# Gated graph network layers followed by top-one expert-routed feed-forward

A Trainium2 kernel in raw Bass, and a series of changes to it. Each change is traced through the code, then its result is given.

The kernel runs UN units of a gated recurrent graph network, then gates every token to one of E experts, scatters token rows into `sorted_rows` by expert, and runs the expert layer over slots of 128 rows. Each engine has its own instruction stream, and its steps are staggered so that TensorE, ScalarE, VectorE and GpSimd work on different units or groups at one time. TensorE writes eight PSUM banks (`pR` to `pX`) that are reused from phase to phase; `pF` carries the token ranks and also `TAB`, the slot tables that tell where each slot's rows and weights lie. Only counting semaphores order the engines: each producer raises a count, and each reader, or the next writer of the same buffer, waits for it. The sync queue loads sorted rows into a ring of six buffers, and GpSimd scatters the finished rows to the output by token number.

## The inputs

The reference program's inputs, by name, type and shape:

~~~text
x: float32 [64, 128, 128]
adj: int32 [64, 128, 128]
L0_gnn_weight: float32 [3, 128, 128]
L0_gnn_w_ih: float32 [384, 128]
L0_gnn_w_hh: float32 [384, 128]
L0_gnn_b_ih: float32 [384]
L0_gnn_b_hh: float32 [384]
L0_ffn_W1: float32 [128, 512]
L0_ffn_b1: float32 [512]
L0_ffn_Wg: float32 [512, 8]
L0_ffn_bg: float32 [8]
L0_ffn_Wd: float32 [8, 512, 128]
L0_ffn_bd: float32 [8, 128]
~~~

## The kernel

This version passes the check below. Parts that the changes do not touch are left out, as marked.

~~~python
import concourse.bass as bass
from concourse import mybir
from contextlib import ExitStack
fp32 = mybir.dt.float32
f32r = mybir.dt.float32r
bf16 = mybir.dt.bfloat16
i32 = mybir.dt.int32
u32 = mybir.dt.uint32
ALU = mybir.AluOpType
ACT = mybir.ActivationFunctionType
AX = mybir.AxisListType
P = 128
GR = 4
NT = GR * P
LAYERS = 3
QUAD = 4
UNITS = QUAD * LAYERS
def build(nc, x, adj, W, w_ih, w_hh, b_ih, b_hh, W1, b1, Wg, bg, Wd, bd, out):
    GRAPHS = x.shape[0]
    GROUPS = GRAPHS // GR
    QUADS = GROUPS // QUAD
    TOK = GRAPHS * P
    HID = W1.shape[1]
    KC = HID // P
    CT = P // KC
    E = Wd.shape[0]
    EPS = 1e-5
    REGION = TOK + P
    ROW = P + 4
    MEAN, RSTD, PROB, TOKEN = P, P + 1, P + 2, P + 3
    SLOTS = (TOK + E * (P - 1)) // P
    SGROUPS = -(-SLOTS // GR)
    FINE = SGROUPS - 3
    RING = 6
    NOBODY = 1 << 20
    EARLY = 8
    ACT_ROWS = 3
    EARLY_SG = (EARLY * GR - E + 1) // GR
    EARLY_SLOTS = EARLY_SG * GR
    LATE_SLOTS = SLOTS - EARLY_SLOTS
    h_out = out.rearrange("a n c -> (a n) c")
    sorted_rows = nc.dram_tensor("sorted_rows", ((E + 1) * REGION, ROW), fp32).ap()
    ctx = ExitStack()
    with ctx:
        def sb(name, shape, dt=fp32):
            return ctx.enter_context(nc.sbuf_tensor(name, shape, dt))
        def sem(name):
            return ctx.enter_context(nc.semaphore(name))
# ... lines 49 to 69 left out
        A = sb("A", [P, QUAD, NT], f32r)
# ... lines 71 to 112 left out
        HT = adj_f[:, 0:2 * KC * NT].rearrange("p (b k n) -> p b k n", b=2, k=KC)
# ... lines 114 to 116 left out
        yb = r_sb[:, :, :].rearrange("p b (s c) -> p b s c", s=GR)
        yo = cand[:, :, :].rearrange("p b (s c) -> p b s c", s=GR)
        bank = [ctx.enter_context(nc.psum_tensor(f"bank{i}", [P, NT], fp32)) for i in range(8)]
        pR, pZ, pGH, pGI, pAG, pT, pF, pX = bank
        WF = (pGI, pF, pX)
        LG = (pX, pAG)
        RANKED = EARLY + 2
        TAB = pF[0:1, P:4 * P]
        hh_in, ih_in, wl_in = sem("hh_in"), sem("ih_in"), sem("wl_in")
        ffn_in = sem("ffn_in")
        padded = sem("padded")
        b_in = sem("b_in")
        x_in, adj_in = [sem("x_in"), sem("x_in_odd")], [sem("adj_in"), sem("adj_in_odd")]
        passed = sem("passed")
# ... lines 131 to 157 left out
        e_out = [e_out, sem("e_out_odd")]
        e_in = [e_in] + [sem(f"e_in{n}") for n in range(1, RING)]
        def hold(eng, s, value):
            if not isinstance(value, int) or value > 0:
                eng.wait_ge(s, value)
        def places(engine, row, sg, top):
            _, found = nc.values_load_multi_w_load_instructions(
                row[0:1, sg * GR:sg * GR + slots(sg)], engines=(engine,), min_val=0, max_val=top,
                skip_runtime_bounds_check_because="VectorE clamps each entry of the tables to this range")
            return found
        def settle(eng):
            eng.sem_inc(passed, 1)
        UN = UNITS * QUADS
        KINDS = {"all": (0, 1, 2), "first": (0,), "later": (1, 2), "inner": (0, 1), "last": (2,)}
        def layer(u):
            return (u % UNITS) // QUAD
        def exists(u):
            return 0 <= u < UN
        def first(u):
            return exists(u) and layer(u) == 0
        def made(kind, u):
            return sum(1 for v in range(u + 1) if layer(v) in KINDS[kind])
        def group(u):
            return (u // UNITS) * QUAD + u % QUAD
        def graph0(u):
            return group(u) * GR
        def ahead(s):
            return (3, 3, 2, 1, 3) if s < 3 else (9, 8, 5, 2, 2)
        STATS, SCALE, NORMAL, SPLIT, EDGES = range(5)
        EARLY_STATS = GROUPS - QUAD
        GATE_STATS = 3 + UNITS
        def before_gate(g):
            return GATE_STATS + (g // QUAD) * UNITS + (g % QUAD) * 2
        FIRST_STEPS = 3
        RETIRE = (6, 12)
        DVE_LOW = (0, 2)
        ACT_UNITS = 2
        FFN_WEIGHTS = UN - 9
        GATE_ROWS = UN - 7
        def landed(n, ways):
            return (n // ways + 1) * (GR * 16)
        def inside(s, n):
            return 0 <= s < n
        FFN_LOADS = 16 * 6
        def slots(sg):
            return min(GR, SLOTS - sg * GR)
        def cols(sg):
            return slots(sg) * P
        def sent(half):
            return sum(slots(sg) for sg in range(SGROUPS) if sg % 2 == half)
        block = ctx.enter_context(nc.Block())
        @block.sync
        def _(sp):
            xv = x.rearrange("g n c -> n g c")
            av = adj.rearrange("g s t -> s g t")
            def load_x(g):
                sp.dma_start(xres[:, g * GR:(g + 1) * GR, :], xv[:, g * GR:(g + 1) * GR, :]).then_inc(x_in[g % 2], 16)
            def load_adj(g):
                sp.dma_start(adj_i[:, g * GR:(g + 1) * GR, :], av[:, g * GR:(g + 1) * GR, :]).then_inc(adj_in[g % 2], 16)
            load_x(0)
            sp.dma_start(wraw[:, 3:6, :], w_hh.rearrange("(g p) e -> p g e", p=P)).then_inc(hh_in, 16)
            load_adj(0)
            for g in range(1, GROUPS):
                if g >= 2:
                    sp.wait_ge(x_in[g % 2], g // 2 * 16)
                    sp.wait_ge(adj_in[g % 2], g // 2 * 16)
                load_x(g)
                load_adj(g)
            sp.dma_start(w1raw[:], W1[:, :]).then_inc(ffn_in, 16)
            sp.dma_start(wd_sb[:].rearrange("p (e k c) -> p e k c", e=E, k=KC),
                         Wd.rearrange("e (k p) c -> p e k c", p=P)).then_inc(ffn_in, 16)
            sp.wait_ge(padded, 1)
            sp.dma_start(wg_sb[:, :, 0:E], Wg.rearrange("(k p) e -> p k e", p=P)).then_inc(ffn_in, 16)
            sp.dma_start(b1c[:], b1.rearrange("(k p) -> p k", p=P), allow_slow_non_contiguous=True).then_inc(ffn_in, 16)
            sp.dma_start(bd_bc[:], bd.rearrange("e c -> (e c)").partition_broadcast(P)).then_inc(ffn_in, 16)
            sp.dma_start(bg_bc[:], bg.partition_broadcast(P)).then_inc(ffn_in, 16)
            sp.wait_ge(c_gp, 8)
            sp.dma_start(sorted_rows[E * REGION:E * REGION + P, :], padrow[:]).then_inc(pad_ok, 16)
            def in_four(block):
                return block.rearrange("(p a) r -> a p r", a=4)
            def load_rows(sg):
                start = places(mybir.EngineType.SP, row_tab, sg, E * REGION)
                if sg >= RING:
                    sp.wait_ge(e_yo, (sg - RING + 1) * GR)
                for j in range(slots(sg)):
                    sp.dma_start(rows[:, sg % RING, j, :], in_four(sorted_rows[bass.ds(start[j], P), :])).then_inc(
                        e_in[sg % RING], 16)
            sp.wait_ge(tab_ok, 1)
            sp.wait_ge(g_early, EARLY * GR * 16)
            for sg in range(RING):
                load_rows(sg)
            sp.wait_ge(t_ends, 1)
            for e in range(E):
                end = sp.value_load(pad_tab[0:1, e:e + 1], min_val=e * REGION, max_val=e * REGION + TOK)
                sp.dma_start(sorted_rows[bass.ds(end, P), :], padrow[:]).then_inc(pad_ok, 16)
            for sg in range(RING, EARLY_SG):
                load_rows(sg)
            sp.wait_ge(tab_ok, 2)
            sp.wait_ge(g_late, (GROUPS - EARLY) * GR * 16)
            sp.wait_ge(pad_ok, (E + 1) * 16)
            for sg in range(EARLY_SG, SGROUPS):
                load_rows(sg)
            sp.wait_ge(e_out[0], sent(0) * 16)
            sp.wait_ge(e_out[1], sent(1) * 16)
        @block.gpsimd
        def _(pool):
            nc.gpsimd.memset(ident[:], 0.0).then_inc(c_id, 1)
            nc.gpsimd.memset(ones[:], 1.0).then_inc(c_msk, 1)
            nc.gpsimd.memset(wg_sb[:], 0.0).then_inc(padded, 1)
# ... lines 267 to 280 left out
            nc.gpsimd.memset(padrow[:, TOKEN:ROW], float(NOBODY)).then_inc(c_gp, 1)
            pool.wait_ge(c_gp, 8)
            nc.gpsimd.memset(used[:, E:E + 1], 0.0).then_inc(t_zero, 1)
            def first_rows_low(u):
                hold(pool, x0hi_ok, made("first", u))
                nc.gpsimd.tensor_tensor(hn_lo[:, u % 2, :], xn[:, u % QUAD, :],
                                        hn_hi[:, u % 2, :].bitcast(fp32), ALU.subtract).then_inc(x0lo_ok, 1)
            def old_state(u):
                g, b = u % QUAD, u % 2
                hold(pool, n_ok, made("all", u))
                nc.gpsimd.tensor_tensor(diff[:, b, :], hT[:, g, :], n_sb[:, b, :], ALU.subtract).then_inc(diff_ok, 1)
                hold(pool, diff_ok, made("all", u))
                nc.gpsimd.tensor_tensor(diff[:, b, :], z_sb[:, g, :], diff[:, b, :], ALU.mult).then_inc(zd_ok, 1)
            def first_step(s):
                if s == 0:
                    first_rows_low(1)
                    row_scale(2)
                if s == 1:
                    row_scale(3)
                    old_state(0)
                if s == 2:
                    first_rows_low(3)
                    old_state(1)
                    state_low(0)
            def state_low(u):
                hold(pool, hthi_ok, made("inner", u))
                nc.gpsimd.tensor_tensor(hT_lo[:, u % QUAD, :], hT[:, u % QUAD, :], hT_hi[:, u % QUAD, :].bitcast(fp32),
                                        ALU.subtract).then_inc(htlo_ok, 1)
            def step_gnn(s):
                if first(s + 1):
                    first_rows_low(s + 1)
                if exists(s - 1):
                    old_state(s - 1)
                u = s + ahead(s)[SCALE]
                if first(u):
                    row_scale(u)
                u = s - 2
                if exists(u) and layer(u) < LAYERS - 1:
                    state_low(u)
                if s in (2 * UNITS, 3 * UNITS, 4 * UNITS):
                    row_scales(s // UNITS - 2)
            def row_scale(u):
                var = mv[:, u % QUAD, :, 1]
                hold(pool, mv_ok, made("first", u))
                nc.gpsimd.tensor_scalar(var, var, EPS, None, ALU.add).then_inc(var_ok, 1)
                if u >= ACT_UNITS:
                    nc.gpsimd.tensor_scalar(shift_by[:, u % QUAD, :], mv[:, u % QUAD, :, 0], -1.0, None,
                                            ALU.mult).then_inc(shift_ok, 1)
                hold(pool, var_ok, made("first", u))
                nc.gpsimd.tensor_tensor(var, var, half[:, 0:GR], ALU.pow).then_inc(rstd_ok, 1)
                if u >= ACT_UNITS:
                    pool.wait_ge(shift_ok, 2 * (made("first", u) - ACT_UNITS) - 1)
                    pool.wait_ge(rstd_ok, made("first", u))
                    nc.gpsimd.tensor_tensor(shift_by[:, u % QUAD, :], shift_by[:, u % QUAD, :], var,
                                            ALU.mult).then_inc(shift_ok, 1)
            def row_scales(batch):
# ... lines 337 to 341 left out
                which = slice(batch * QUAD * GR, (batch + 1) * QUAD * GR)
                nc.gpsimd.tensor_scalar(gshift[:, which], xrow[:, which, MEAN], -1.0, None, ALU.mult).then_inc(g_shift, 1)
                pool.wait_ge(g_rstd, batch + 1)
                pool.wait_ge(g_shift, 2 * batch + 1)
                nc.gpsimd.tensor_tensor(gshift[:, which], gshift[:, which], var, ALU.mult).then_inc(g_shift, 1)
            def gate_step(s):
                g = s - 3
                if s == 3:
                    row_scales(QUADS - 1)
                if inside(g, GROUPS):
                    if g == 0:
                        pool.wait_ge(g_tok, 1)
                    pool.wait_ge(g_prob, g + 1)
                    pool.wait_ge(g_pos, g + 1)
                    settle(pool)
                    for j in range(GR):
                        nc.gpsimd.indirect_dma_start(
                            out=sorted_rows, out_offset=bass.IndirectOffsetOnAxis(ap=pos[:, g, j:j + 1], axis=0),
                            in_=xrow[:, g * GR + j, :], in_offset=None).then_inc(g_early if g < EARLY else g_late, 16)
            def step(s):
                if inside(s - 1, SGROUPS):
                    b = (s - 1) % 2
                    pool.wait_ge(e_home, s)
                    for j in range(slots(s - 1)):
                        if s - 1 >= FINE:
                            pool.wait_ge(e_yo, (s - 1) * GR + j + 1)
                            settle(pool)
                        elif j == 0:
                            pool.wait_ge(e_yo, s * GR)
                            settle(pool)
                        nc.gpsimd.indirect_dma_start(
                            out=h_out, out_offset=bass.IndirectOffsetOnAxis(
                                ap=home[:, s - 1, j:j + 1], axis=0),
                            in_=yo[:, b, j, :], in_offset=None, bounds_check=TOK - 1, oob_is_err=False).then_inc(e_out[b], 16)
            row_scale(0)
            row_scale(1)
# ... lines 378 to 388 left out
        def _(pe):
# ... lines 390 to 397 left out
            def fused(l):
                nc.tensor.matmul(WF[l][:, 0:3 * P], wT[:, 3 + l, :], wT[:, 0:3, :].rearrange("p g e -> p (g e)"),
                                 start=True, stop=True).then_inc(wf_ps, 1)
# ... lines 401 to 409 left out
                    last = nc.tensor.transpose(pT[:, j * P:(j + 1) * P], src[:, u % QUAD, j * P:(j + 1) * P], ident[:])
                last.then_inc(t_ps, 1)
            def neighbours(u):
                if layer(u) == 0:
                    hold(pe, adj_ok, made("first", u))
                    hold(pe, x0hi_ok, made("first", u))
                    if u in DVE_LOW:
                        pe.wait_ge(x0lo_first, DVE_LOW.index(u) + 1)
                    else:
                        pe.wait_ge(x0lo_ok, made("first", u) - sum(v < u for v in DVE_LOW))
                else:
                    hold(pe, hnhi_ok, made("later", u))
                    hold(pe, hnlo_ok, made("later", u))
                for j in range(GR):
                    c = slice(j * P, (j + 1) * P)
                    nc.tensor.matmul(pAG[:, c], hn_hi[:, u % 2, c], A[:, u % QUAD, c], start=True, stop=False)
                    last = nc.tensor.matmul(pAG[:, c], hn_lo[:, u % 2, c], A[:, u % QUAD, c], start=False, stop=True)
                last.then_inc(ag_ps, 1)
            def rehearse(count):
                for _ in range(count):
                    nc.tensor.matmul(pAG[:], blank[:, 0:P], blank[:], start=True, stop=True)
            def opening():
                pe.wait_ge(blank_ok, 1)
                rehearse(11)
                pe.wait_ge(c_id, 2)
                pe.wait_ge(hh_in, 16)
                weight_turned(1, pZ, hh_tr)
                pe.wait_ge(ih_in, 16)
                weight_turned(0, pR, ih_tr)
                pe.wait_ge(wl_in, 16)
                weight_turned(2, pGH, wl_tr)
                rehearse(4)
                unit_turned(0)
                pe.wait_ge(wt_sb, 2)
                fused(0)
                neighbours(0)
                pe.wait_ge(whi_done, 1)
                pe.wait_ge(wlo_done, 1)
# ... lines 448 to 494 left out
                if exists(u):
                    neighbours(u)
            def turned(g):
                pe.wait_ge(g_xn_act, g + 1)
                if g >= ACT_ROWS:
                    pe.wait_ge(g_xn, g - ACT_ROWS + 1)
                hold(pe, g_xlo, g)
                for j in range(GR):
                    last = nc.tensor.transpose(pT[:, j * P:(j + 1) * P], xn[:, g % 4, j * P:(j + 1) * P], ident[:])
                last.then_inc(g_t, 1)
            HB = (pR, pZ, pGH, pGI)
            def hidden(xb, chunks, done, n=NT):
                for k in chunks:
                    w = slice(k * P, (k + 1) * P)
                    three(HB[k][:, 0:n], w1_hi[:, w], w1_lo[:, w], hT_hi[:, xb, 0:n], hT_lo[:, xb, 0:n],
                          start=True, stop=True).then_inc(done, 1)
            def gate_step(s):
                if inside(s + 1, GROUPS):
                    turned(s + 1)
                if s == EARLY + 4:
                    table(1)
                if s + 1 == GROUPS:
                    hold(pe, g_xlo, GROUPS)
                    turned_rows(0)
                if s == GROUPS:
                    rows_ready(0)
                    pe.wait_ge(g_h, GROUPS * KC - 2)
                    hidden(0, (0, 1), e_w1)
                    turned_rows(1)
                if inside(s, GROUPS):
                    if s == 0:
                        pe.wait_ge(w1_hi_done, 1)
                        pe.wait_ge(w1_lo_done, 1)
                        for read in (r_ok, z_ok, rhn_ok, cand_ok):
                            pe.wait_ge(read, UN)
                    pe.wait_ge(g_xhi, s + 1)
                    pe.wait_ge(g_xlo, s + 1)
                    hold(pe, g_h, s * KC - 2)
                    hidden(s % 2, (0, 1), g_w1)
                if inside(s - 1, GROUPS):
                    if s == 1:
                        pe.wait_ge(ffn_in, FFN_LOADS)
                    pe.wait_ge(g_h, s * KC)
                    hold(pe, g_lgT, s - 2)
                    for k in range(KC):
                        quarter = HT[:, (s - 1) % 2, k, :].rearrange("p (g q t) -> p q g t", g=GR, q=P // CT)
                        for q in range(P // CT):
                            last = nc.tensor.matmul(LG[(s - 1) % 2][q * CT:(q + 1) * CT, 0:P], wg_sb[:, k, :], quarter[:, q, :, :],
                                                    start=(k == 0), stop=(k == KC - 1), tile_position=(0, q * CT))
                    last.then_inc(g_lg, 1)
                if inside(s, GROUPS):
                    hold(pe, g_h, s * KC)
                    hidden(s % 2, (2, 3), g_w1)
                if s == GROUPS:
                    pe.wait_ge(g_h, GROUPS * KC)
                    hidden(0, (2, 3), e_w1)
                if inside(s - 2, GROUPS):
                    b = (s - 2) % 2
                    if s == 2:
                        pe.wait_ge(c_msk, 3)
                        pe.wait_ge(x1_ok, GROUPS)
                    pe.wait_ge(g_oh, s - 1)
                    hold(pe, g_pos, s - 2)
                    if s == EARLY + 4:
                        pe.wait_ge(tab_ok, 1)
                    nc.tensor.matmul(pF[:, 0:(GR + 1) * E], before[:], oh[:, b, :, :].rearrange("p g e -> p (g e)"),
                                     start=True, stop=False)
                    for j in range(1, GR + 1):
                        last = nc.tensor.matmul(pF[:, j * E:(GR + 1) * E], ones[:],
                                                oh[:, b, 0:GR + 1 - j, :].rearrange("p g e -> p (g e)"),
                                                start=False, stop=(j == GR))
                    last.then_inc(g_rk, 1)
            def table(n):
                pe.wait_ge(t_made, n * 3)
                hold(pe, tab_ok, n - 1)
                if n == 1:
                    pe.wait_ge(g_pos, RANKED)
                for k in range(3):
                    last = nc.tensor.matmul(TAB[:, k * P:(k + 1) * P], tab[:, k:k + 1], ident[:],
                                            start=True, stop=True)
                last.then_inc(tab_ps, 1)
            def rows_ready(sg):
                pe.wait_ge(e_xhi, sg + 1)
                pe.wait_ge(e_xlo, sg + 1)
                hold(pe, e_h, sg * KC)
            def turned_rows(sg):
                pe.wait_ge(e_xn, sg * GR + slots(sg))
                for j in range(slots(sg)):
                    last = nc.tensor.transpose(pT[:, j * P:(j + 1) * P], xn[:, sg % 2, j * P:(j + 1) * P], ident[:])
                last.then_inc(e_t, 1)
            held = []
            def weights_at(sg):
                if sg == 0:
                    pe.wait_ge(tab_ok, 1)
                if sg == EARLY_SG:
                    pe.wait_ge(tab_ok, 2)
                return places(mybir.EngineType.PE, wd_tab, sg, (E - 1) * KC * P)
            def expert(sg, j, o, at):
                for k in range(KC):
                    last = nc.tensor.matmul(o, HT[:, sg % 2, k, j * P:(j + 1) * P], wd_sb[:, bass.ds(at + k * P, P)],
                                            start=(k == 0), stop=(k == KC - 1))
                return last
            def slot_alone(sg, j, at):
                n = sg * GR + j
                k = n - FINE * GR
                hold(pe, e_yb, n - 2 if k >= 3 else (0, (FINE - 1) * GR, FINE * GR)[k])
                expert(sg, j, YB[(n - FINE * GR) % 3][:, 0:P], at[j]).then_inc(e_y, 1)
            YB = (pF, pAG, pX)
            def step(s):
                if inside(s, SGROUPS):
                    rows_ready(s)
                    hidden(s % 2, (0, 1), e_w1)
                    at = weights_at(s - 1)
                    hidden(s % 2, (2, 3), e_w1)
                    if s == SGROUPS - 2:
                        held.append(weights_at(s))
                if inside(s + 1, SGROUPS):
                    turned_rows(s + 1)
                if inside(s - 1, SGROUPS):
                    o = (pX, pAG)[(s - 1) % 2]
                    if s - 1 < 2:
                        pe.wait_ge(g_lgT, GROUPS - 1 + (s - 1))
                    pe.wait_ge(e_h, s * KC)
                    if s - 1 < FINE:
                        hold(pe, e_yb, (s - 2) * GR)
                        for j in range(GR):
                            last = expert(s - 1, j, o[:, j * P:(j + 1) * P], at[j])
                        last.then_inc(e_y, GR)
                    else:
                        for j in range(GR):
                            slot_alone(s - 1, j, at)
# ... lines 626 to 640 left out
            opening()
            for s in range(UN):
                step_gnn(s)
            for s in range(3):
                step_gnn(UN + s)
                gate_step(s)
            for s in range(3, GROUPS + 1):
                gate_step(s)
            step(1)
            gate_step(GROUPS + 1)
            step(2)
            table(2)
            for s in range(3, SGROUPS - 1):
# ... lines 654 to 656 left out
        def _(act):
# ... lines 658 to 664 left out
            def opening():
                act.wait_ge(blank_ok, 1)
                nc.scalar.activation(wake[:], blank[:, 0:1], ACT.Sigmoid)
                act.wait_ge(hh_tr, 1)
                nc.scalar.activation(whh_hi[:], pZ[:, 0:3 * P], ACT.Copy).then_inc(whi_done, 1)
                act.wait_ge(ih_tr, 1)
                nc.scalar.activation(wT[:, 0:3, :].rearrange("p g e -> p (g e)"), pR[:, 0:3 * P], ACT.Copy).then_inc(wt_sb, 1)
                act.wait_ge(wl_tr, 1)
                nc.scalar.activation(wT[:, 3:6, :].rearrange("p g e -> p (g e)"), pGH[:, 0:3 * P], ACT.Copy).then_inc(wt_sb, 1)
                rows_high(0)
                act.wait_ge(t_ps, 1)
                nc.scalar.activation(hT_hi[:, 0, :], pT[:], ACT.Copy).then_inc(h0hi_ok, 1)
                fused_high(0)
                act.wait_ge(h0lo_ok, 1)
                nc.scalar.activation(hT[:, 0, :], pT[:], ACT.Copy).then_inc(h0_ok, 1)
# ... lines 680 to 702 left out
            def reset(u):
                hold(act, r_ps, made("all", u))
                nc.scalar.activation(r_sb[:, u % 2, :], pR[:], ACT.Sigmoid, bias=bsum[:, 0:1]).then_inc(r_ok, 1)
# ... lines 706 to 765 left out
            HB = (pR, pZ, pGH, pGI)
            def gate_step(s):
                if s > 0 and inside(s + 1, GROUPS):
                    turned_high(s + 1)
                if s + 1 == GROUPS:
                    expert_high(0)
                if s == GROUPS:
                    gelus(0, 0, (0, 1), e_w1, e_h)
                    expert_high(1)
                if inside(s, GROUPS):
                    hold(act, g_lg, s - 1)
                    gelus(s % 2, s, (0, 1), g_w1, g_h)
                if s == 0:
                    turned_high(1)
                    new_state(UN - 1)
                if inside(s + 3, GROUPS):
                    gate_rows(s + 3, 0)
                if inside(s - 2, GROUPS):
                    b = (s - 2) % 2
                    act.wait_ge(g_sh, s - 1)
                    hold(act, g_prob, s - 3)
                    nc.scalar.activation(th[:, b, :, :], sh[:, b, :, :], ACT.Tanh, scale=0.5).then_inc(g_th, 1)
                if inside(s, GROUPS):
                    gelus(s % 2, s, (2, 3), g_w1, g_h)
                if s == GROUPS:
                    gelus(0, 0, (2, 3), e_w1, e_h)
# ... lines 792 to 795 left out
            def step(s):
                hold(act, e_y, (s - 1) * GR)
                gelus(s % 2, s, range(KC), e_w1, e_h, cols(s))
                if inside(s + 1, SGROUPS):
                    expert_high(s + 1)
# ... lines 801 to 808 left out
        def _(dve):
# ... lines 810 to 813 left out
            def row_stats(u, part):
                dve.wait_ge(x_in[group(u) % 2], (group(u) // 2 + 1) * 16)
                for j in part:
                    last = nc.vector.bn_stats(stats[:, u % QUAD, j, :], xres[:, graph0(u) + j, :])
                if part[-1] == GR - 1:
                    last.then_inc(bn_ok, 1)
            def row_moments(u):
                dve.wait_ge(bn_ok, made("first", u))
                for j in range(GR):
                    last = nc.vector.bn_aggr(mv[:, u % QUAD, j, :], stats[:, u % QUAD, j, :])
                last.then_inc(mv_ok, 1)
# ... lines 825 to 827 left out
            def gate_stats(g, j):
                return nc.vector.bn_stats(gstats[:, g % 2, j, :], xres[:, g * GR + j, :])
# ... lines 830 to 835 left out
            def gate_moments(g):
                dve.wait_ge(g_bn, g + 1)
                for j in range(GR):
                    last = nc.vector.bn_aggr(xrow[:, g * GR + j, MEAN:PROB], gstats[:, g % 2, j, :])
                last.then_inc(g_mv, 1)
# ... lines 841 to 844 left out
            def turned_low(g):
                dve.wait_ge(g_xhi, g + 1)
                tt(hT_lo[:, g % 2, :], pT[:], hT_hi[:, g % 2, :].bitcast(fp32), ALU.subtract).then_inc(g_xlo, 1)
            def adjacency(u):
                dve.wait_ge(adj_in[group(u) % 2], (group(u) // 2 + 1) * 16)
                ts(A[:, u % QUAD, :].rearrange("p (g n) -> p g n", g=GR),
                   adj_i[:, graph0(u):graph0(u) + GR, :], 0, None, ALU.not_equal).then_inc(adj_ok, 1)
            def first_rows_low(u):
                dve.wait_ge(h0hi_ok, made("first", u))
                tt(hT_lo[:, u % QUAD, :], pT[:], hT_hi[:, u % QUAD, :].bitcast(fp32), ALU.subtract).then_inc(h0lo_ok, 1)
            def fused_low(l):
                dve.wait_ge(whi_done, l + 2)
                tt(wf_lo[:, l, :], WF[l][:, 0:3 * P], wf_hi[:, l, :].bitcast(fp32), ALU.subtract).then_inc(wlo_done, 1)
            def rows_low_early(u):
                dve.wait_ge(x0hi_ok, made("first", u))
                tt(hn_lo[:, u % 2, :], xn[:, u % QUAD, :], hn_hi[:, u % 2, :].bitcast(fp32), ALU.subtract).then_inc(x0lo_first, 1)
            def opening():
                row_stats(0, range(GR))
                row_moments(0)
                normal_rows(0)
                adjacency(0)
                rows_low_early(0)
                dve.wait_ge(whi_done, 1)
                tt(whh_lo[:], pZ[:, 0:3 * P], whh_hi[:].bitcast(fp32), ALU.subtract).then_inc(wlo_done, 1)
                first_rows_low(0)
                fused_low(0)
                row_stats(1, range(GR))
                row_moments(1)
            def first_step(s):
                u = s + 1
                neighbours_low(s)
                if s == 0:
                    adjacency(1)
                    dve.wait_ge(b_in, 32)
                    tt(bsum[:], bi[:], bh[:], ALU.add).then_inc(c_dv, 1)
                    row_stats(2, (0, 1))
                    normal_rows(1)
                if s == 1:
                    row_stats(3, range(GR))
                    row_moments(3)
                    adjacency(2)
                    rows_low_early(2)
                if s == 2:
                    adjacency(3)
                reset(s)
                candidate(s)
                if s == 0:
                    row_stats(2, (2, 3))
                    row_moments(2)
                first_rows_low(u)
                if s == 1:
                    fused_low(1)
                    fused_low(2)
                if s == 2:
                    state(0)
            def neighbours_low(u):
                hold(dve, aghi_ok, made("all", u))
                tt(ag_lo[:, u % 2, :], pAG[:], ag_hi[:, u % 2, :].bitcast(fp32), ALU.subtract).then_inc(aglo_ok, 1)
            def reset(u):
                hold(dve, r_ok, made("all", u))
                stt(cand[:, u % 2, :], pGH[:], bh[:, 2:3], r_sb[:, u % 2, :], ALU.add, ALU.mult).then_inc(rhn_ok, 1)
            def candidate(u):
                hold(dve, in_ps, made("all", u))
                hold(dve, rhn_ok, made("all", u))
                tt(cand[:, u % 2, :], pGI[:], cand[:, u % 2, :], ALU.add).then_inc(cand_ok, 1)
            def state(u):
                hold(dve, zd_ok, made("all", u))
                tt(hT[:, u % QUAD, :], n_sb[:, u % 2, :], diff[:, u % 2, :], ALU.add).then_inc(h_ok, 1)
            def normal_rows(u):
                dve.wait_ge(rstd_ok, made("first", u))
                for j in range(GR):
                    last = normalise(u, j)
                last.then_inc(xn_ok, 1)
# ... lines 918 to 978 left out
            ROUTE, PLACE, SOFT = 3, 3, 4
            def gate_step(s):
# ... lines 981 to 1026 left out
                if route:
                    dve.wait_ge(g_sh, s - 1)
                    stt(mt[:, b, :, :], sh[:, b, :, :], 0.0, rev[:], ALU.is_ge, ALU.mult).then_inc(g_dve, 1)
                if place:
                    dve.wait_ge(g_place, m + 2)
# ... lines 1032 to 1037 left out
                if place:
                    dve.wait_ge(g_place, m + 3)
                    nc.vector.tensor_copy(pos[:, s - 3, :], posf[:, d, :]).then_inc(g_pos, 1)
                if stat:
                    gate_stats(measured, 3).then_inc(g_bn, 1)
                if route:
                    dve.wait_ge(g_dve, n + 3)
                    tt(oh[:, b, 0:GR, :], mt[:, b, :, :], mv8[:, b, :].unsqueeze(2).to_broadcast([P, GR, E]),
                       ALU.is_equal).then_inc(g_oh, 1)
                if stat:
                    gate_moments(measured)
                if s == EARLY + 4:
                    tabled(0, EARLY_SLOTS, 1)
                if turn:
                    turned_low(s + 1)
                if s + 1 in (GROUPS, GROUPS + 1):
                    split_rows(s + 1 - GROUPS)
                if s == EARLY + 3:
                    full_blocks_placed()
                if route:
                    dve.wait_ge(g_th, s - 1)
                    ts(den[:, b, :, :], th[:, b, :, :], -1.0, 1.0, ALU.mult, ALU.add).then_inc(g_pdve, 1)
                if norm:
                    dve.wait_ge(g_rstd, (s + 3) // QUAD + 1)
# ... lines 1062 to 1067 left out
                if route:
                    dve.wait_ge(g_pdve, k + 2)
                    stt(ex[:, b, :, :], th[:, b, :, :], 1.0, num[:, b, :, :], ALU.add, ALU.mult).then_inc(g_pdve, 1)
                if route:
                    dve.wait_ge(g_pdve, k + 3)
                    red(ssum[:, b, :], ex[:, b, :, :], AX.X, ALU.add).then_inc(g_pdve, 1)
                if route:
                    dve.wait_ge(g_pdve, k + 4)
                    nc.vector.reciprocal(xrow[:, (s - 2) * GR:(s - 1) * GR, PROB], ssum[:, b, :]).then_inc(g_prob, 1)
                if place:
                    dve.wait_ge(g_base, s - 2)
            def tabled(first, count, nth):
                dve.wait_ge(tab_ps, nth)
                nc.vector.tensor_copy(tables[:, :, first:first + count],
                                      TAB.rearrange("o (k p) -> o k p", k=3)[:, :, 0:count]).then_inc(tab_ok, 1)
            def full_blocks_counted():
                tt(nf[:], base[:], ecap[:], ALU.subtract).then_inc(t_ch, 1)
                dve.wait_ge(t_ch, 3)
                nc.vector.tensor_copy(ni[:], nf[:]).then_inc(t_ch, 1)
                dve.wait_ge(t_ch, 4)
                ts(ni[:], ni[:], 7, None, ALU.arith_shift_right).then_inc(t_ch, 1)
                dve.wait_ge(t_ch, 5)
                nc.vector.tensor_copy(nblk[:], ni[:]).then_inc(t_ch, 1)
                dve.wait_ge(t_ch, 6)
                tt(cumt[:], tri[:], nblk[:].unsqueeze(1).to_broadcast([P, E, E]), ALU.mult).then_inc(t_ch, 1)
                ts(skip[:], nblk[:], float(-P), float(REGION), ALU.mult, ALU.add).then_inc(t_ch, 1)
                dve.wait_ge(t_ch, 8)
                red(cum[:], cumt[:], AX.X, ALU.add).then_inc(t_ch, 1)
                dve.wait_ge(t_ch, 9)
                ts(le[:], cum[:], slot[:, 0:1], None, ALU.is_le).then_inc(t_ch, 1)
                tt(room[:], nblk[:], cum[:], ALU.subtract).then_inc(t_ch, 1)
            def full_blocks_placed():
                dve.wait_ge(t_ch, 11)
                red(esum[:], le[:], AX.X, ALU.add).then_inc(t_ch, 1)
                tt(cum[:], le[:], skip[:], ALU.mult).then_inc(t_ch, 1)
                dve.wait_ge(t_ch, 13)
                red(rsum[:], cum[:], AX.X, ALU.add).then_inc(t_ch, 1)
                ts(tab[:, 1:2], esum[:], float(E - 1), float(KC * P), ALU.min, ALU.mult).then_inc(t_made, 1)
                ts(tab[:, 2:3], esum[:], float(E - 1), float(P), ALU.min, ALU.mult).then_inc(t_made, 1)
                dve.wait_ge(t_ch, 14)
                stt(rsum[:], slot[:], float(P), rsum[:], ALU.mult, ALU.add).then_inc(t_ch, 1)
# ... lines 1109 to 1150 left out
            def split_rows(sg):
                n = cols(sg)
                dve.wait_ge(e_xhi, sg + 1)
                tt(hT_lo[:, sg % 2, 0:n], pT[:, 0:n], hT_hi[:, sg % 2, 0:n].bitcast(fp32), ALU.subtract).then_inc(e_xlo, 1)
            def rows_normal(sg):
                b, r = sg % 2, sg % RING
                dve.wait_ge(e_in[r], landed(sg, RING) - (GR - slots(sg)) * 16)
                hold(dve, e_t, sg - 1)
                for j in range(slots(sg)):
                    last = ts(xn[:, b, j * P:(j + 1) * P], rows[:, r, j, 0:P], rows[:, r, j, MEAN:MEAN + 1],
                              rows[:, r, j, RSTD:RSTD + 1], ALU.subtract, ALU.mult)
                last.then_inc(e_xn, slots(sg))
            def step(s):
                fine = s - 1 >= FINE
                if inside(s + 1, SGROUPS) and not fine:
                    split_rows(s + 1)
                if inside(s + 2, SGROUPS):
                    rows_normal(s + 2)
                if inside(s - 1, SGROUPS):
                    b, r = (s - 1) % 2, (s - 1) % RING
                    o = (pX, pAG)[b]
                    if s >= 3:
                        dve.wait_ge(e_out[b], landed(s - 3, 2))
                    if s - 1 == 0:
                        dve.wait_ge(tab_ok, 1)
                    if s - 1 == EARLY_SG:
                        dve.wait_ge(tab_ok, 2)
                    at = places(mybir.EngineType.DVE, bd_tab, s - 1, (E - 1) * P)
                    nc.vector.tensor_copy(home[:, s - 1, 0:slots(s - 1)], rows[:, r, 0:slots(s - 1), TOKEN]).then_inc(e_home, 1)
                    def product(j, y):
                        return tt(yb[:, b, j, :], y, bd_bc[:, bass.ds(at[j], P)], ALU.add)
                    def result(j):
                        return stt(yo[:, b, j, :], yb[:, b, j, :], rows[:, r, j, PROB:PROB + 1], rows[:, r, j, 0:P],
                                   ALU.mult, ALU.add)
                    if fine:
                        for j in range(slots(s - 1)):
                            n = (s - 1) * GR + j
                            dve.wait_ge(e_y, n + 1)
                            product(j, YB[(n - FINE * GR) % 3][:, 0:P]).then_inc(e_yb, 1)
                            dve.wait_ge(e_yb, n + 1)
                            result(j).then_inc(e_yo, 1)
                            if j == 0 and inside(s + 1, SGROUPS):
                                split_rows(s + 1)
                    else:
                        dve.wait_ge(e_y, s * GR)
                        for j in range(GR):
                            last = product(j, o[:, j * P:(j + 1) * P])
                        last.then_inc(e_yb, GR)
                        dve.wait_ge(e_yb, s * GR)
                        for j in range(GR):
                            last = result(j)
                        last.then_inc(e_yo, GR)
            YB = (pF, pAG, pX)
            opening()
            for s in range(FIRST_STEPS):
                first_step(s)
            for s in range(FIRST_STEPS, UN):
                step_gnn(s)
            for s in range(3):
                step_gnn(UN + s)
                gate_step(s)
            for s in range(3, EARLY + 3):
                gate_step(s)
            full_blocks_counted()
            gate_step(EARLY + 3)
            for s in range(EARLY + 4, GROUPS - 1):
                gate_step(s)
            rows_normal(0)
            gate_step(GROUPS - 1)
            rows_normal(1)
            gate_step(GROUPS)
            rows_normal(2)
# ... lines 1223 to 1230 left out
_INS = ['x', 'adj', 'L0_gnn_weight', 'L0_gnn_w_ih', 'L0_gnn_w_hh', 'L0_gnn_b_ih', 'L0_gnn_b_hh',
        'L0_ffn_W1', 'L0_ffn_b1', 'L0_ffn_Wg', 'L0_ffn_bg', 'L0_ffn_Wd', 'L0_ffn_bd']
def kernel(**inputs):
# ... lines 1234 to 1239 left out
    for name in _INS:
        a = _np.ascontiguousarray(inputs[name])
        arrays[f"in_{name}_dram"] = a
        args.append(nc.dram_tensor(f"in_{name}_dram", a.shape, _mybir.dt.from_np(a.dtype), kind="ExternalInput").ap())
    shape = inputs['x'].shape
    args.append(nc.dram_tensor("out_0_dram", shape, _mybir.dt.float32, kind="ExternalOutput").ap())
# ... lines 1246 to 1249 left out
~~~

## The check

Each version is built for the chip and then run in the instruction-level simulator with its race detector on. The run must end, and the outputs must be finite and agree with the reference within bounds. A version can fail by a data race (a PSUM bank conflict among them), a semaphore race, a deadlock, NaN or inf, wrong values, a read of memory that it has not written, or a refusal by the build. The simulator fills memory that was never written with NaN and refuses most reads of bytes that still belong to an earlier tile.

## Change 1, to the kernel above

~~~diff
--- before.py
+++ after.py
@@ -525,8 +525,8 @@
                     if s == 0:
                         pe.wait_ge(w1_hi_done, 1)
                         pe.wait_ge(w1_lo_done, 1)
-                        for read in (r_ok, z_ok, rhn_ok, cand_ok):
-                            pe.wait_ge(read, UN)
+                        pe.wait_ge(r_ok, UN)
+                        pe.wait_ge(z_ok, UN)
                     pe.wait_ge(g_xhi, s + 1)
                     pe.wait_ge(g_xlo, s + 1)
                     hold(pe, g_h, s * KC - 2)
@@ -543,6 +543,9 @@
                                                     start=(k == 0), stop=(k == KC - 1), tile_position=(0, q * CT))
                     last.then_inc(g_lg, 1)
                 if inside(s, GROUPS):
+                    if s == 0:
+                        pe.wait_ge(rhn_ok, UN)
+                        pe.wait_ge(cand_ok, UN)
                     hold(pe, g_h, s * KC)
                     hidden(s % 2, (2, 3), g_w1)
                 if s == GROUPS:
~~~

This change moves TensorE's waits on `rhn_ok` and `cand_ok` from before the first two `hidden` chunks of `gate_step(0)` to before the last two. Two things are to be checked: whether `r_ok` and `z_ok` at `UN` cover every read of `pR` and `pZ` that the first chunks overwrite, and whether the moved waits still precede every gate matmul into `pGH` and `pGI`.

`HB = (pR, pZ, pGH, pGI)`, so `hidden(s % 2, (0, 1), g_w1)` writes only `pR` and `pZ`. The waits for `r_ok` and `z_ok` at UN still stand before it; ScalarE's `reset` raises `r_ok` once per unit as it reads `pR`. The two waits that left this place count VectorE's `stt` on `pGH[:]` and its `tt` on `pGI[:]`, which touch neither `pR` nor `pZ`. VectorE's opening read of `pZ` for `whh_lo` is covered by `pe.wait_ge(wlo_done, 1)` in TensorE's opening. The first chunks lose no protection.

At s == 0 `inside(s - 1, GROUPS)` is false, so no logit matmul comes between. TensorE next meets the waits on `rhn_ok` and `cand_ok`, then `hidden(s % 2, (2, 3), g_w1)`, the first gate matmuls into `pGH` and `pGI`. Each count rises once per unit, so UN means that the last unit's reads are complete. Later gate matmuls follow in the same queue. A wait placed later in its queue holds back fewer instructions than before, so it closes no circle.

Verdict: it passes the check.

Result: the version passed the check.

## Change 2, to the kernel above

~~~diff
--- before.py
+++ after.py
@@ -555,7 +555,7 @@
                         pe.wait_ge(x1_ok, GROUPS)
                     pe.wait_ge(g_oh, s - 1)
                     hold(pe, g_pos, s - 2)
-                    if s == EARLY + 4:
+                    if s == EARLY + 5:
                         pe.wait_ge(tab_ok, 1)
                     nc.tensor.matmul(pF[:, 0:(GR + 1) * E], before[:], oh[:, b, :, :].rearrange("p g e -> p (g e)"),
                                      start=True, stop=False)
@@ -564,11 +564,11 @@
                                                 oh[:, b, 0:GR + 1 - j, :].rearrange("p g e -> p (g e)"),
                                                 start=False, stop=(j == GR))
                     last.then_inc(g_rk, 1)
+                    if s == EARLY + 4:
+                        table(1)
             def table(n):
                 pe.wait_ge(t_made, n * 3)
                 hold(pe, tab_ok, n - 1)
-                if n == 1:
-                    pe.wait_ge(g_pos, RANKED)
                 for k in range(3):
                     last = nc.tensor.matmul(TAB[:, k * P:(k + 1) * P], tab[:, k:k + 1], ident[:],
                                             start=True, stop=True)
~~~

This change issues `table(1)` after the ranking matmuls of `gate_step(EARLY + 4)`, drops its wait on `g_pos`, and moves the `tab_ok` wait one step later. Two things are to be checked: whether VectorE's read of the ranks in `pF` is kept apart from `table`'s writes to that bank, and whether `tab_ps` can arrive without TensorE needing anything VectorE does after `tabled`.

With EARLY = 8, TensorE's `gate_step(11)` ranks group 9 into `pF`, and VectorE turns those ranks into `pos[:, s - 3, :]` in its `gate_step(12)`, raising `g_pos` to 10. The diff adds a call of `table(1)` after the ranking, but the call under `if s == EARLY + 4:` right behind `turned(s + 1)` still stands. That first call now waits only for `t_made` at 3, fed by `full_blocks_placed` in VectorE's `gate_step(11)`; its `hold` on `tab_ok` is for 0 and emits nothing. So it can write `TAB`, partition 0 of `pF`, while VectorE reads group 9's ranks from `pF`. The Trainium skill's PSUM page says that such a pair in one bank and quadrant collides even at disjoint columns, and that the read returns wrong data.

`tab_ps` does arrive: the first call needs nothing that VectorE does after `tabled`. With the `tab_ok` wait at step 13, the step-12 ranking and the second call are also unordered against `tabled`'s read. VectorE issues `tabled` after the `pos` copy, so the rank read collides first.

Verdict: it fails with a data race.

Result: the version failed with a data race.

~~~text
PsumBankConflict: PSUM bank conflict (core 0): DVE READ(bank6) and the earlier PE WRITE(bank6) both use PSUM bank 6, partitions 0-31, and nothing orders them: the earlier instruction is PE instruction #1960 and engine DVE is only synchronized with PE instructions through #1953. Two engines may not access one 2048-byte PSUM bank within the same 32-partition quadrant at the same time, reads included and whether or not their bytes overlap (here partitions 0-0 on PE and 0-127 on DVE): the bank is one single-ported RAM per partition and the hardware does not arbitrate. On trn2 the NEFF runs to completion and NRT reports TRAINIUM_NC_ERROR_TYPE_PSUM_COLLISION (NRT_EXEC_COMPLETED_WITH_ERR, code 1004), a colliding read can return corrupted data and a colliding Activation or DVE write is mostly dropped; measured for every pairing of a PE write, an Activation read or write and a DVE read or write in one block, clean across quadrants and across banks. Order the two with a semaphore wait, or put them on different banks. (neuron-cc's scheduler fences such pairs, in a pass concourse does not run; Tile serializes the accesses to each PSUM bank.)
[cut]
~~~

## Change 3, to the kernel above

~~~diff
--- before.py
+++ after.py
@@ -555,8 +555,6 @@
                         pe.wait_ge(x1_ok, GROUPS)
                     pe.wait_ge(g_oh, s - 1)
                     hold(pe, g_pos, s - 2)
-                    if s == EARLY + 4:
-                        pe.wait_ge(tab_ok, 1)
                     nc.tensor.matmul(pF[:, 0:(GR + 1) * E], before[:], oh[:, b, :, :].rearrange("p g e -> p (g e)"),
                                      start=True, stop=False)
                     for j in range(1, GR + 1):
~~~

This change removes TensorE's wait on `tab_ok` before the ranking matmuls of `gate_step(EARLY + 4)`. Two things are to be checked: whether the remaining waits on `g_oh` and `g_pos` keep those matmuls from writing bank `pF` while `tabled` reads `TAB`, and whether the `TAB` values survive in `pF` until `tabled` has copied them, given the ranking's `start=True`.

In `gate_step(12)`, with EARLY = 8, TensorE writes `TAB`, which is `pF[0:1, P:4 * P]`, in `table(1)`, and later the ranking into `pF[:, 0:(GR + 1) * E]`. Before the ranking stand `pe.wait_ge(g_oh, s - 1)`, for 11, and `hold(pe, g_pos, s - 2)`, for 10. In VectorE's `gate_step(12)` the copy into `pos[:, s - 3, :]` brings `g_pos` to 10 and the `tt` into `oh` brings `g_oh` to 11. Both are issued ahead of `tabled(0, EARLY_SLOTS, 1)`. The two counts are therefore met before the copy out of `TAB` has finished, and the count that this copy raises, `tab_ok`, is no longer awaited there.

The ranking's `start=True` clears `has_written` bits and no data, and its columns end below 128 for E up to 25, so the table values stay in place. The read of them is still unsafe. The Trainium skill's PSUM page says that a TensorE write and a VectorE read in one bank and quadrant collide even at disjoint columns. The ranking writes all 128 partitions of `pF` while `tabled` reads partition 0, with nothing ordering the two.

Verdict: it fails with a data race.

Result: the version failed with a data race.

~~~text
PsumBankConflict: PSUM bank conflict (core 0): PE WRITE(bank6) and the earlier DVE READ(bank6) both use PSUM bank 6, partitions 0-31, and nothing orders them: the earlier instruction is DVE instruction #787 and engine PE is only synchronized with DVE instructions through #786. Two engines may not access one 2048-byte PSUM bank within the same 32-partition quadrant at the same time, reads included and whether or not their bytes overlap (here partitions 0-0 on DVE and 0-127 on PE): the bank is one single-ported RAM per partition and the hardware does not arbitrate. On trn2 the NEFF runs to completion and NRT reports TRAINIUM_NC_ERROR_TYPE_PSUM_COLLISION (NRT_EXEC_COMPLETED_WITH_ERR, code 1004), a colliding read can return corrupted data and a colliding Activation or DVE write is mostly dropped; measured for every pairing of a PE write, an Activation read or write and a DVE read or write in one block, clean across quadrants and across banks. Order the two with a semaphore wait, or put them on different banks. (neuron-cc's scheduler fences such pairs, in a pass concourse does not run; Tile serializes the accesses to each PSUM bank.)
[cut]
~~~
